# A change to a kernel

A Trainium2 kernel in Tile for eight cores. Each change is traced through the code before it is run; then its result is given, and at the end why.

## The inputs

From the reference program:

~~~python
kernel_name = 'mk_conv_preact_d1_conv_nchw512_a931c7'
_drawn_inputs = setup_float32
def setup_float32(seed: int = 0):
    np.random.seed(seed)
    _w = jnp.asarray
    def _rec_inputs():
        import jax
        import jax.numpy as jnp
        _gk = jax.random.key(0)
        x = -7.109e-05 + 0.9999 * jax.random.normal(jax.random.fold_in(_gk, 1), (8, 512, 128, 128), jnp.float32)
        return x
    x = _rec_inputs()
    def _L0_conv_setup():
        import jax, jax.numpy as jnp
        import numpy as np
        GROUPS = 32
        C = 512
        CG = C // GROUPS
        B, H, W = (8, 128, 128)
        EPS = 1e-05
        def _gn(x, w, b):
            m = jnp.mean(x, axis=(2, 3), keepdims=True)
            v = jnp.mean((x - m) ** 2, axis=(2, 3), keepdims=True)
            xn = (x - m) * jax.lax.rsqrt(v + EPS)
            return xn * w[None, :, None, None] + b[None, :, None, None]
        def _conv1x1(x, w, b):
            return jnp.einsum('nchw,oc->nohw', x, w) + b[None, :, None, None]
        key = jax.random.key(0)
        ks = jax.random.split(key, 12)
        s = lambda k, shape: jax.random.normal(k, shape, dtype=jnp.float32) * 0.05
        return {'x': jax.random.normal(ks[0], (B, C, H, W), dtype=jnp.float32), 'w_cc': s(ks[1], (CG, 2 * CG)), 'b_cc': s(ks[2], (CG,)), 'gn1_w': jnp.ones((CG,), jnp.float32), 'gn1_b': jnp.zeros((CG,), jnp.float32), 'w_s1': s(ks[3], (CG, CG)), 'b_s1': s(ks[4], (CG,)), 'w_ph': s(ks[5], (CG, CG)), 'b_ph': s(ks[6], (CG,)), 'w_pw': s(ks[7], (CG, CG)), 'b_pw': s(ks[8], (CG,)), 'w_s3': s(ks[9], (CG, CG, 3, 3)), 'b_s3': s(ks[10], (CG,)), 'gn2_w': jnp.ones((CG,), jnp.float32), 'gn2_b': jnp.zeros((CG,), jnp.float32)}
    _L0_conv_all = _L0_conv_setup()
    _L0_conv_in = {k: v for k, v in _L0_conv_all.items() if k in ('w_cc', 'b_cc', 'gn1_w', 'gn1_b', 'w_s1', 'b_s1', 'w_ph', 'b_ph', 'w_pw', 'b_pw', 'w_s3', 'b_s3', 'gn2_w', 'gn2_b', )}
    del _L0_conv_all
    return {
        "x": x,
        "L0_conv_w_cc": _L0_conv_in["w_cc"],
        "L0_conv_b_cc": _L0_conv_in["b_cc"],
        "L0_conv_gn1_w": _L0_conv_in["gn1_w"],
        "L0_conv_gn1_b": _L0_conv_in["gn1_b"],
        "L0_conv_w_s1": _L0_conv_in["w_s1"],
        "L0_conv_b_s1": _L0_conv_in["b_s1"],
        "L0_conv_w_ph": _L0_conv_in["w_ph"],
        "L0_conv_b_ph": _L0_conv_in["b_ph"],
        "L0_conv_w_pw": _L0_conv_in["w_pw"],
        "L0_conv_b_pw": _L0_conv_in["b_pw"],
        "L0_conv_w_s3": _L0_conv_in["w_s3"],
        "L0_conv_b_s3": _L0_conv_in["b_s3"],
        "L0_conv_gn2_w": _L0_conv_in["gn2_w"],
        "L0_conv_gn2_b": _L0_conv_in["gn2_b"],
    }
def setup_float32(seed=0):
    import zlib
    import numpy as np
    out = dict(_drawn_inputs(seed))
    spreads = {'L0_conv_gn1_w': (1.0, 0.2),
     'L0_conv_gn1_b': (0.0, 0.8),
     'L0_conv_gn2_w': (1.0, 0.6),
     'L0_conv_gn2_b': (0.0, 0.8)}
    factors = {'L0_conv_w_s1': 22.983,
     'L0_conv_b_s1': 8.0,
     'L0_conv_w_ph': 8.0,
     'L0_conv_b_ph': 8.0,
     'L0_conv_w_pw': 8.0,
     'L0_conv_b_pw': 8.0,
     'L0_conv_b_s3': 64.0}
    for name, (base, spread) in spreads.items():
        noise = np.random.default_rng([zlib.crc32(name.encode()), seed]).standard_normal(out[name].shape)
        drawn = base * np.exp(spread * noise) if base else spread * noise
        out[name] = jnp.asarray(drawn.astype(out[name].dtype))
    for name, factor in factors.items():
        out[name] = (out[name] * factor).astype(out[name].dtype)
    return out
def setup_inputs():
    return {k: jnp.asarray(v).astype(jnp.bfloat16) for k, v in setup_float32(0).items()}
~~~

## The kernel

This version passes the check below.

~~~python
import numpy as np
from concourse import mybir
import concourse.bass as bass
from concourse.replica_groups import get_dma_mask_from_physical, logical_to_physical_core_id
BF = mybir.dt.bfloat16
F32 = mybir.dt.float32
ALU = mybir.AluOpType
ACTF = mybir.ActivationFunctionType
AX = mybir.AxisListType
STEPS = 35
ROOT = 11
SLOTS = 3
GROUPS = 256
NPIX = 16384
EPS = 1e-5
assert 7 * STEPS + ROOT == GROUPS
def input_shard_spec():
    return {}
def _low_bit(mask):
    return mask & -mask
def _tables():
    p = np.arange(128)
    rb, c = p // 16, p % 16
    same = (rb[:, None] == np.arange(8)[None, :]).astype(np.float32)
    dn = (rb[:, None] + 1 == np.arange(8)[None, :]).astype(np.float32)
    up = (rb[:, None] - 1 == np.arange(8)[None, :]).astype(np.float32)
    mask = np.concatenate([same, dn, up], 1)
    avg_all = np.full((128, 128), 1.0 / (128 * 2048), np.float32)
    avg_ch = (c[:, None] == c[None, :]).astype(np.float32) / 8.0
    rep = np.zeros((128, 128), np.float32)
    rep[:16] = (np.arange(16)[:, None] == c[None, :])
    return np.concatenate([mask, avg_all, avg_ch, rep], 1).astype(np.float32)
def kernel(tc, ins, outs):
    nc = tc.nc
    x, out = ins["x"], outs[0]
    xv = x[:, :, :, :].rearrange("b (g c) (s r q) w -> (b g) r c s (q w)", c=16, r=8, q=2)
    ov = out[:, :, :, :].rearrange("b (g c) (s r q) w -> (b g) r c s (q w)", c=16, r=8, q=2)
    pid_sp = nc.sync.partition_id()
    pid_act = nc.scalar.partition_id()
    sync_dep = mybir.DependencyInfo(mybir.DependencyClass.Sync, mybir.DependencyReason.DATA)
    tab = nc.inline_tensor(_tables(), "tab")
    from contextlib import ExitStack
    with ExitStack() as es:
        const = es.enter_context(tc.tile_pool(name="const", bufs=1))
        work = es.enter_context(tc.tile_pool(name="work", bufs=2))
        small = es.enter_context(tc.tile_pool(name="small", bufs=4))
        ypool = es.enter_context(tc.tile_pool(name="yp", bufs=3, space=bass.MemoryType.PSUM))
        ppool = es.enter_context(tc.tile_pool(name="pp", bufs=1, space=bass.MemoryType.PSUM))
        qpool = es.enter_context(tc.tile_pool(name="pq", bufs=1, space=bass.MemoryType.PSUM))
        NX = 9
        xts = [const.tile([128, 16, 128], BF, name=f"xt{i}") for i in range(NX)]
        def load(k):
            xt = xts[k % NX]
            src = xv[bass.ds((pid_act * STEPS + (ROOT - 1 - k + GROUPS)) % GROUPS, 1)]
            nc.scalar.dma_start(out=xt[:].rearrange("p (s q) w -> p s (q w)", q=2), in_=src.rearrange("g r c s f -> (g r) c s f"),
                                **({"cond": (pid_act != 0)} if k >= ROOT else {}))
        def flat(t):
            return t[:].rearrange("p h w -> p (h w)")
        def mat(ap):
            return ap.rearrange("p r o -> p (r o)")
        load(0)
        warmup = const.tile([128, 512], BF, name="warmup")
        nc.vector.memset(warmup[:], 0.0)
        def param(n):
            return ins["L0_conv_" + n]
        wT = const.tile([16, 2, 16], BF, name="wT")
        nc.sync.dma_start(out=wT[:, 0], in_=param("w_ph")[:, :].rearrange("o j -> j o"))
        nc.sync.dma_start(out=wT[:, 1], in_=param("w_pw")[:, :].rearrange("o j -> j o"))
        w1 = const.tile([16, 16], BF, name="w1")
        nc.gpsimd.dma_start(out=w1[:], in_=param("w_s1")[:, :])
        b1 = const.tile([16, 1], BF, name="b1")
        nc.gpsimd.dma_start(out=b1[:], in_=param("b_s1")[:].rearrange("(c o) -> c o", o=1))
        vb = const.tile([128, 5], BF, name="vb")
        for i, n in enumerate(["b_ph", "b_pw", "gn1_b", "gn2_w", "gn2_b"]):
            nc.gpsimd.dma_start(out=vb[:, i:i + 1], in_=param(n)[:].rearrange("(r c o) -> r c o", r=1, o=1).to_broadcast([8, 16, 1]))
        w3c = const.tile([16, 16, 9], BF, name="w3c")
        nc.sync.dma_start(out=w3c[:], in_=param("w_s3")[:, :, :, :].rearrange("o c a b -> c o (a b)"))
        T = const.tile([128, 24 + 3 * 128], F32, name="T")
        nc.sync.dma_start(out=T[:], in_=tab[:, :])
        mask, avg_all, avg_ch = T[:, 0:24], T[:, 24:152], T[:, 152:280]
        w3b = const.tile([128, 16, 9], BF, name="w3b")
        rep = const.tile([16, 128], BF, name="rep")
        mhalf = const.tile([128, 1], F32, name="mhalf")
        nc.vector.memset(mhalf[:], -0.5)
        epst = const.tile([128, 2], F32, name="epst")
        nc.vector.memset(epst[:, 0:1], 0.0)
        nc.vector.memset(epst[:, 1:2], EPS)
        warm = const.tile([128, 1], F32, name="warm")
        nc.scalar.activation(warm[:], mhalf[:], ACTF.Sigmoid)
        load(1)
        w1r = const.tile([16, 8, 16], BF, name="w1r")
        wTr = const.tile([16, 2, 8, 16], BF, name="wTr")
        comp = const.tile([128, 34], F32, name="comp")
        vec = const.tile([128, 5], F32, name="vec")
        whc = const.tile([128, 32], F32, name="whc")
        wh = const.tile([128, 8, 16], BF, name="wh")
        ww = const.tile([128, 8, 16], BF, name="ww")
        pb = const.tile([128, 2], F32, name="pb")
        cw = const.tile([128, 1], F32, name="cw")
        gn2w, gn2b = vec[:, 3:4], vec[:, 4:5]
        def gate_weights_mm():
            nc.vector.tensor_copy(w1r[:], w1[:].rearrange("k (r c) -> k r c", r=1).to_broadcast([16, 8, 16]))
            nc.vector.tensor_copy(wTr[:], wT[:].rearrange("k s (r o) -> k s r o", r=1).to_broadcast([16, 2, 8, 16]))
            pc = qpool.tile([128, 512], F32, name="pq")
            nc.tensor.matmul(pc[:, 0:32], mat(w1r[:]), wT[:].rearrange("k s o -> k (s o)"), start=True, stop=True)
            for s in range(2):
                nc.tensor.matmul(pc[:, 32 + s:33 + s], mat(wTr[:, s]), b1[:], start=True, stop=True)
            nc.vector.tensor_copy(rep[:], T[0:16, 280:408])
            nc.tensor.matmul(pc[:, 64:208], rep[:], w3c[:].rearrange("c o t -> c (o t)"), start=True, stop=True)
            return pc
        def gate_weights(pc):
            nc.vector.tensor_copy(comp[:], pc[:, 0:34])
            nc.vector.tensor_scalar(whc[:], comp[:, 0:32], 1.0 / 128, None, ALU.mult)
            nc.vector.tensor_copy(ww[:], whc[:, 16:32].rearrange("p (r o) -> p r o", r=1).to_broadcast([128, 8, 16]))
            same3 = mask[:, 0:8].rearrange("p (r o) -> p r o", o=1).to_broadcast([128, 8, 16])
            nc.vector.tensor_tensor(wh[:], whc[:, 0:16].rearrange("p (r o) -> p r o", r=1).to_broadcast([128, 8, 16]), same3, ALU.mult)
        def biases():
            nc.vector.tensor_copy(vec[:], vb[:])
            nc.vector.tensor_tensor(pb[:], comp[:, 32:34], vec[:, 0:2], ALU.add)
        def channel_weight():
            nc.scalar.activation(cw[:], vec[:, 2:3], ACTF.Sigmoid)
        wown = const.tile([128, 3, 8, 16], BF, name="wown")
        wadj = [const.tile([128, 3, 8, 16], BF, name=f"wadj{q}") for q in range(2)]
        wcor = [const.tile([128, 3, 2, 16], BF, name=f"wcor{q}") for q in range(2)]
        t1 = [const.tile([128, 3, 8, 16], F32, name=f"t1{q}") for q in range(2)]
        t2 = [const.tile([128, 3, 8, 16], F32, name=f"t2{q}") for q in range(2)]
        def taps(a, n):
            return w3b[:, :, 3 * a:3 * a + 3].rearrange("p (r o) b -> p b r o", r=1).to_broadcast([128, 3, n, 16])
        def band(i):
            return mask[:, 8 * i:8 * i + 8].rearrange("p (b r o) -> p b r o", b=1, o=1).to_broadcast([128, 3, 8, 16])
        def conv_weights(pc):
            nc.vector.tensor_copy(w3b[:].rearrange("p o t -> p (o t)"), pc[:, 64:208])
            nc.vector.tensor_tensor(wown[:], taps(1, 8), band(0), ALU.mult)
        def conv_weights_adjacent(eng, q):
            eng.tensor_tensor(t1[q][:], taps(2 - 2 * q, 8), band(0), ALU.mult)
            eng.tensor_tensor(t2[q][:], taps(2 * q, 8), band(1 + q), ALU.mult)
            eng.tensor_tensor(wadj[q][:], t1[q][:], t2[q][:], ALU.add)
            eng.memset(wcor[q][:], 0.0)
            eng.tensor_tensor(wcor[q][:, :, q:q + 1, :], taps(2 * q, 1),
                              mask[:, 7 - 7 * q:8 - 7 * q].rearrange("p (b r o) -> p b r o", b=1, r=1).to_broadcast([128, 3, 1, 16]), ALU.mult)
        def warm_pe(n):
            y = ypool.tile([128, 2, 4, 128], F32, name="y")
            for _ in range(n):
                nc.tensor.matmul(y[:, 0], warmup[:, 0:128], warmup[:], start=True, stop=True)
        NSX = 2
        sxs = [const.tile([128, 16, 132], BF, name=f"sx{i}") for i in range(NSX)]
        for t in sxs:
            nc.vector.memset(t[:, :, 0:2], 0.0)
            nc.vector.memset(t[:, :, 130:132], 0.0)
        slots = [[const.tile([128, 2048], BF, name=f"slot{i}_{r}") for r in range(7)] for i in range(SLOTS)]
        all_slots = [t[:] for s in slots for t in s]
        cc = es.enter_context(tc.collective(replica_groups=[list(range(8))], shared_outs=all_slots, sems=SLOTS * 8 + 1))
        recv = [cc.sems[7 * i:7 * i + 7] for i in range(SLOTS)]
        cred = cc.sems[7 * SLOTS:8 * SLOTS]
        sig = cc.sems[8 * SLOTS]
        stores = []
        def pairs(ap):
            return ap.rearrange("p (s q) w -> p q s w", q=2)
        def store(i, tile_ap):
            d = nc.sync.dma_start(out=ov[i], in_=tile_ap.rearrange("p (s f) -> p s f", s=8), cond=(pid_sp == 0))
            if len(stores) >= 4:
                tc.add_manual_dep(d.ins, stores[-4].ins.name, sync_dep, reason="keep the queues short for the signals")
            stores.append(d)
        class Group:
            def __init__(self, k):
                self.x = xts[k % NX]
        live = [Group(k) for k in range(STEPS)]
        def halve(k):
            g = live[k]
            g.h1 = work.tile([128, 16, 64], F32, name="h1")
            (nc.gpsimd if k else nc.vector).tensor_tensor(g.h1[:], g.x[:, :, 0:64], g.x[:, :, 64:128], ALU.add)
        def square(k):
            g = live[k]
            g.st = small.tile([128, 2], F32, name="st")
            junk = work.tile([128, 2048], BF, name="junk", bufs=1)
            nc.scalar.activation(junk[:], flat(g.x), ACTF.Square, accum_out=g.st[:, 1:2])
        def rowsum(k):
            g = live[k]
            g.rows = small.tile([128, 16], F32, name="rows")
            nc.vector.tensor_reduce(g.rows[:], g.h1[:], AX.X, ALU.add)
            nc.vector.tensor_reduce(g.st[:, 0:1], g.rows[:], AX.X, ALU.add)
        def stats_mm(k, pp):
            g = live[k]
            g.pp = pp
            nc.tensor.matmul(pp[:, 144:146], avg_all, g.st[:], start=True, stop=True)
        def stats_var(k):
            g = live[k]
            g.me = small.tile([128, 2], F32, name="me")
            nc.vector.tensor_tensor(g.me[:], g.pp[:, 144:146], epst[:], ALU.add)
            var = small.tile([128, 1], F32, name="var")
            nc.vector.scalar_tensor_tensor(var[:], g.me[:, 0:1], g.me[:, 0:1], g.me[:, 1:2], ALU.mult, ALU.subtract, reverse1=True)
            g.rs = small.tile([128, 1], F32, name="rs")
            nc.gpsimd.tensor_tensor(g.rs[:], var[:], mhalf[:], ALU.pow)
            g.m128 = small.tile([128, 1], F32, name="m128")
            nc.vector.tensor_scalar(g.m128[:], g.me[:, 0:1], 128.0, None, ALU.mult)
        def normalise(k):
            g = live[k]
            g.xn = work.tile([128, 16, 128], BF, name="xn", bufs=3)
            nc.vector.tensor_scalar(flat(g.xn), flat(g.x), g.me[:, 0:1], g.rs[:], ALU.subtract, ALU.mult)
        def normalise_rows(k):
            g = live[k]
            g.rowsn = small.tile([128, 16], BF, name="rowsn")
            nc.vector.tensor_scalar(g.rowsn[:], g.rows[:], g.m128[:], g.rs[:], ALU.subtract, ALU.mult)
        def gate_mm(k, pp):
            g = live[k]
            g.pg = pp
            for j in range(16):
                nc.tensor.matmul(pp[:, 0:128], mat(ww[:]), g.xn[:, j, :], start=(j == 0), stop=(j == 15))
            nc.tensor.matmul(pp[:, 128:144], mat(wh[:]), g.rowsn[:], start=True, stop=True)
        def gates(k):
            g = live[k]
            g.pw = small.tile([128, 128], BF, name="pw")
            nc.scalar.activation(g.pw[:], g.pg[:, 0:128], ACTF.Sigmoid, bias=pb[:, 1:2])
            g.ph = small.tile([128, 16, 2], BF, name="ph")
            nc.scalar.activation(g.ph[:], g.pg[:, 128:144].rearrange("p (h t) -> p h t", t=1).to_broadcast([128, 16, 2]),
                                 ACTF.Sigmoid, bias=pb[:, 0:1])
        def gate_w(k, r=slice(0, 16)):
            g = live[k]
            if r.start == 0:
                g.sx1 = work.tile([128, 16, 128], BF, name="sx1")
            n = r.stop - r.start
            nc.vector.tensor_tensor(g.sx1[:, r, :], g.xn[:, r, :], g.pw[:].rearrange("p (r w) -> p r w", r=1).to_broadcast([128, n, 128]), ALU.mult)
        def gate_h(k, r=slice(0, 16)):
            g = live[k]
            g.sx = sxs[k % NSX]
            n = r.stop - r.start
            nc.vector.tensor_tensor(g.sx[:, r, 2:130].rearrange("p h (w t) -> p h w t", t=2),
                                    g.sx1[:, r, :].rearrange("p h (w t) -> p h w t", t=2),
                                    g.ph[:, r, :].rearrange("p h (w t) -> p h w t", w=1).to_broadcast([128, n, 64, 2]), ALU.mult)
        def weigh(k):
            g = live[k]
            g.xc = work.tile([128, 16, 128], BF, name="xc")
            nc.scalar.activation(flat(g.xc), flat(g.xn), ACTF.Identity, scale=cw[:])
        def mains(k, h):
            g = live[k]
            if h == 0:
                g.y = []
                g.bst = small.tile([128, 4, 6], F32, name="bst")
            y = ypool.tile([128, 2, 4, 128], F32, name="y")
            g.y.append(y)
            src = pairs(g.sx[:, 8 * h:8 * h + 8, :])
            for i in range(2):
                for q in range(2):
                    p, W = (1 - q, wadj[q]) if i else (q, wown)
                    for b in range(3):
                        nc.tensor.matmul(y[:, q], mat(W[:, b]), src[:, p, :, 1 + b:129 + b], start=(i == 0 and b == 0), stop=(i == 1 and b == 2))
                        yield
        def corners(k, h):
            g = live[k]
            y = g.y[h]
            src = pairs(g.sx[:])
            for b in range(3):
                for q in range(2):
                    lo, hi = (max(4 * h, 1), 4 * h + 4) if q == 0 else (4 * h, min(4 * h + 4, 7))
                    d = 2 * q - 1
                    K = slice(96, 128) if q == 0 else slice(0, 32)
                    M = slice(0, 32) if q == 0 else slice(96, 128)
                    nc.tensor.matmul(y[M, q, lo - 4 * h:hi - 4 * h, :], wcor[q][K, b].rearrange("p r o -> p (r o)"),
                                     src[K, 1 - q, lo + d:hi + d, 1 + b:129 + b], start=False, stop=True, skip_group_check=True)
        def conv_stats(k, h):
            g = live[k]
            for q in range(2):
                nc.vector.bn_stats(g.bst[:, 2 * h + q, :], g.y[h][:, q].rearrange("p s w -> p (s w)"))
        def conv_aggr(k):
            g = live[k]
            g.mv = small.tile([128, 2], F32, name="mv")
            nc.vector.bn_aggr(g.mv[:], g.bst[:].rearrange("p a b -> p (a b)"))
            nc.vector.scalar_tensor_tensor(g.mv[:, 1:2], g.mv[:, 0:1], g.mv[:, 0:1], g.mv[:, 1:2], ALU.mult, ALU.add)
        def conv_mm(k):
            g = live[k]
            g.pq = qpool.tile([128, 512], F32, name="pq")
            nc.tensor.matmul(g.pq[:, 0:2], avg_ch, g.mv[:], start=True, stop=True)
        def conv_scale(k):
            g = live[k]
            me2 = small.tile([128, 2], F32, name="me2")
            nc.vector.tensor_tensor(me2[:], g.pq[:, 0:2], epst[:], ALU.add)
            var2 = small.tile([128, 1], F32, name="var2")
            nc.vector.scalar_tensor_tensor(var2[:], me2[:, 0:1], me2[:, 0:1], me2[:, 1:2], ALU.mult, ALU.subtract, reverse1=True)
            rs2 = small.tile([128, 1], F32, name="rs2")
            nc.gpsimd.tensor_tensor(rs2[:], var2[:], mhalf[:], ALU.pow)
            g.me2, g.rs2 = me2, rs2
        def conv_shift(k):
            g = live[k]
            g.a2 = small.tile([128, 1], F32, name="a2")
            nc.vector.tensor_scalar(g.a2[:], g.rs2[:], gn2w, None, ALU.mult)
            g.b2 = small.tile([128, 1], F32, name="b2")
            nc.vector.scalar_tensor_tensor(g.b2[:], g.me2[:, 0:1], g.a2[:], gn2b, ALU.mult, ALU.subtract, reverse1=True)
        def spatial(k, h):
            g = live[k]
            if h == 0:
                g.s = work.tile([128, 16, 128], BF, name="s")
                g.res = work.tile([128, 2048], BF, name="res", bufs=3)
            nc.scalar.activation(pairs(g.s[:, 8 * h:8 * h + 8, :]), g.y[h][:], ACTF.Sigmoid, bias=g.b2[:], scale=g.a2[:])
        def product(k, h):
            g = live[k]
            r = slice(8 * h, 8 * h + 8)
            nc.vector.tensor_tensor(g.s[:, r, :], g.s[:, r, :], g.xc[:, r, :], ALU.mult)
        def residual(k, h):
            g = live[k]
            r, f = slice(8 * h, 8 * h + 8), slice(1024 * h, 1024 * h + 1024)
            (nc.gpsimd if k else nc.vector).tensor_tensor(g.res[:, f], flat(g.s)[:, f], flat(g.x)[:, f], ALU.add)
        def send(k):
            g = live[k]
            res = g.res
            sk = slots[k % SLOTS]
            for arm in tc.SwitchCoreId([mybir.EngineType.Pool], n=128):
                rank = arm.logical % 8
                root = arm.logical - rank
                rp = logical_to_physical_core_id(root)
                if rank:
                    if k >= SLOTS:
                        cc.wait_inc(cred[k % SLOTS], 1, block_collective=True)
                    cc.remote_dma(sk[rank - 1][:], res[:], remote_sem=recv[k % SLOTS][rank - 1], pid=rp % 8,
                                  routing_id=arm.pa.rid, dma_engine_mask=get_dma_mask_from_physical(int(arm), rp))
                else:
                    peers = [logical_to_physical_core_id(root + r) for r in range(1, 8)]
                    if k == 0:
                        cc.wait_entry_barrier(synchronizes=all_slots)
                    if k >= SLOTS:
                        for i, p in enumerate(peers):
                            cc.remote_sem_update(cred[k % SLOTS], pid=p % 8, routing_id=arm.pa.rid,
                                                 dma_engine_mask=_low_bit(get_dma_mask_from_physical(rp, p)),
                                                 release=[sk[i][:]], local_sem=sig)
                        cc.wait_inc(sig, 7, block_collective=True)
                    for i, p in enumerate(peers):
                        cc.wait_inc(recv[k % SLOTS][i], get_dma_mask_from_physical(p, rp).bit_count(), acquire=[sk[i][:]])
            if k < ROOT:
                store(ROOT - 1 - k, res[:])
            for r in range(7):
                store((r + 1) * STEPS + ROOT - 1 - k, sk[r][:])
        lo, hi, both = slice(0, 8), slice(8, 16), slice(0, 16)
        def step(k):
            def on(f, j, *args):
                if 0 <= j < STEPS:
                    f(j, *args)
            on(conv_stats, k - 1, 1)
            on(normalise_rows, k + 1)
            on(conv_aggr, k - 1)
            on(normalise, k + 1)
            on(weigh, k)
            on(square, k + 2)
            if NX - 2 <= k + 6 < STEPS:
                load(k + 6)
            m0 = mains(k, 0) if k < STEPS else iter(())
            for _ in range(8):
                next(m0, None)
            on(conv_mm, k - 1)
            for _ in m0:
                pass
            on(conv_scale, k - 1)
            on(rowsum, k + 2)
            on(conv_shift, k - 1)
            on(corners, k, 0)
            on(conv_stats, k, 0)
            pp = ppool.tile([128, 512], F32, name="pp") if k + 1 < STEPS else None
            on(gate_mm, k + 1, pp)
            on(stats_mm, k + 2, pp)
            on(spatial, k - 1, 0)
            on(gates, k + 1)
            on(spatial, k - 1, 1)
            on(halve, k + 3)
            on(product, k - 1, 0)
            if k == 1:
                on(residual, k - 1, 0)
                on(product, k - 1, 1)
                on(residual, k - 1, 1)
                on(send, k - 1)
            on(stats_var, k + 2)
            if k > 1:
                on(residual, k - 1, 0)
            on(gate_w, k + 1)
            on(gate_h, k + 1)
            if k < STEPS:
                for _ in mains(k, 1):
                    pass
            on(corners, k, 1)
            if k > 1:
                on(product, k - 1, 1)
                on(residual, k - 1, 1)
                on(send, k - 1)
        def fill():
            warm_pe(7)
            pc = gate_weights_mm()
            warm_pe(3)
            halve(0)
            square(0)
            halve(1)
            square(1)
            rowsum(0)
            pp = ppool.tile([128, 512], F32, name="pp")
            stats_mm(0, pp)
            warm_pe(3)
            gate_weights(pc)
            stats_var(0)
            conv_weights(pc)
            conv_weights_adjacent(nc.gpsimd, 0)
            conv_weights_adjacent(nc.gpsimd, 1)
            normalise(0)
            normalise_rows(0)
            biases()
            pp = ppool.tile([128, 512], F32, name="pp")
            gate_mm(0, pp)
            gates(0)
            channel_weight()
            rowsum(1)
            stats_mm(1, pp)
            warm_pe(3)
            square(2)
            gate_w(0, lo)
            gate_h(0, lo)
            gate_w(0, hi)
            gate_h(0, hi)
            for _ in mains(0, 0):
                pass
            corners(0, 0)
            stats_var(1)
            normalise(1)
            normalise_rows(1)
            weigh(0)
            halve(2)
            m1 = mains(0, 1)
            for _ in range(6):
                next(m1)
            pp = ppool.tile([128, 512], F32, name="pp")
            gate_mm(1, pp)
            for _ in m1:
                pass
            conv_stats(0, 0)
            gates(1)
            rowsum(2)
            stats_mm(2, pp)
            corners(0, 1)
            gate_w(1)
            gate_h(1)
            stats_var(2)
            halve(3)
        for k in range(2, NX - 2):
            load(k)
        E = mybir.EngineType
        with tc.manual_schedule(engines={E.PE, E.DVE, E.Activation, E.Pool}):
            fill()
            for k in range(1, STEPS + 1):
                step(k)
~~~

## The check

Each version is built for the chip and then run in the instruction-level simulator with its race detector on. The run must end, and the outputs must be finite and agree with the reference within bounds. A version can fail by a data race, a semaphore race, a deadlock, NaN or inf, wrong values, a read of memory that it has not written, or a refusal by the build. The simulator fills memory that was never written with NaN and refuses most reads of bytes that still belong to an earlier tile. Tile gives a tile its slot at its first write; tiles of one tag take their slots in the order in which the code first writes them, while other ready work may be reordered; a deadlock over slots is found when the kernel is built.

## Change 1, to the kernel above

~~~diff
--- before.py
+++ after.py
@@ -9,7 +9,7 @@
 AX = mybir.AxisListType
 STEPS = 35
 ROOT = 11
-SLOTS = 3
+SLOTS = 4
 GROUPS = 256
 NPIX = 16384
 EPS = 1e-5
@@ -47,7 +47,7 @@
         ypool = es.enter_context(tc.tile_pool(name="yp", bufs=3, space=bass.MemoryType.PSUM))
         ppool = es.enter_context(tc.tile_pool(name="pp", bufs=1, space=bass.MemoryType.PSUM))
         qpool = es.enter_context(tc.tile_pool(name="pq", bufs=1, space=bass.MemoryType.PSUM))
-        NX = 9
+        NX = 7
         xts = [const.tile([128, 16, 128], BF, name=f"xt{i}") for i in range(NX)]
         def load(k):
             xt = xts[k % NX]
@@ -122,8 +122,8 @@
         wown = const.tile([128, 3, 8, 16], BF, name="wown")
         wadj = [const.tile([128, 3, 8, 16], BF, name=f"wadj{q}") for q in range(2)]
         wcor = [const.tile([128, 3, 2, 16], BF, name=f"wcor{q}") for q in range(2)]
-        t1 = [const.tile([128, 3, 8, 16], F32, name=f"t1{q}") for q in range(2)]
-        t2 = [const.tile([128, 3, 8, 16], F32, name=f"t2{q}") for q in range(2)]
+        t1 = [const.tile([128, 3, 8, 16], BF, name=f"t1{q}") for q in range(2)]
+        t2 = [const.tile([128, 3, 8, 16], BF, name=f"t2{q}") for q in range(2)]
         def taps(a, n):
             return w3b[:, :, 3 * a:3 * a + 3].rearrange("p (r o) b -> p b r o", r=1).to_broadcast([128, 3, n, 16])
         def band(i):
@@ -167,7 +167,7 @@
         live = [Group(k) for k in range(STEPS)]
         def halve(k):
             g = live[k]
-            g.h1 = work.tile([128, 16, 64], F32, name="h1")
+            g.h1 = work.tile([128, 16, 64], F32, name="h1", bufs=1)
             (nc.gpsimd if k else nc.vector).tensor_tensor(g.h1[:], g.x[:, :, 0:64], g.x[:, :, 64:128], ALU.add)
         def square(k):
             g = live[k]
@@ -195,7 +195,7 @@
             nc.vector.tensor_scalar(g.m128[:], g.me[:, 0:1], 128.0, None, ALU.mult)
         def normalise(k):
             g = live[k]
-            g.xn = work.tile([128, 16, 128], BF, name="xn", bufs=3)
+            g.xn = work.tile([128, 16, 128], BF, name="xn")
             nc.vector.tensor_scalar(flat(g.xn), flat(g.x), g.me[:, 0:1], g.rs[:], ALU.subtract, ALU.mult)
         def normalise_rows(k):
             g = live[k]
@@ -217,7 +217,7 @@
         def gate_w(k, r=slice(0, 16)):
             g = live[k]
             if r.start == 0:
-                g.sx1 = work.tile([128, 16, 128], BF, name="sx1")
+                g.sx1 = work.tile([128, 16, 128], BF, name="sx1", bufs=1)
             n = r.stop - r.start
             nc.vector.tensor_tensor(g.sx1[:, r, :], g.xn[:, r, :], g.pw[:].rearrange("p (r w) -> p r w", r=1).to_broadcast([128, n, 128]), ALU.mult)
         def gate_h(k, r=slice(0, 16)):
@@ -289,7 +289,7 @@
             g = live[k]
             if h == 0:
                 g.s = work.tile([128, 16, 128], BF, name="s")
-                g.res = work.tile([128, 2048], BF, name="res", bufs=3)
+                g.res = work.tile([128, 2048], BF, name="res")
             nc.scalar.activation(pairs(g.s[:, 8 * h:8 * h + 8, :]), g.y[h][:], ACTF.Sigmoid, bias=g.b2[:], scale=g.a2[:])
         def product(k, h):
             g = live[k]
@@ -316,11 +316,14 @@
                     peers = [logical_to_physical_core_id(root + r) for r in range(1, 8)]
                     if k == 0:
                         cc.wait_entry_barrier(synchronizes=all_slots)
+                    if k > SLOTS:
+                        cc.wait_inc(sig, 7, block_collective=True)
                     if k >= SLOTS:
                         for i, p in enumerate(peers):
                             cc.remote_sem_update(cred[k % SLOTS], pid=p % 8, routing_id=arm.pa.rid,
                                                  dma_engine_mask=_low_bit(get_dma_mask_from_physical(rp, p)),
                                                  release=[sk[i][:]], local_sem=sig)
+                    if k == STEPS - 1:
                         cc.wait_inc(sig, 7, block_collective=True)
                     for i, p in enumerate(peers):
                         cc.wait_inc(recv[k % SLOTS][i], get_dma_mask_from_physical(p, rp).bit_count(), acquire=[sk[i][:]])
@@ -339,8 +342,8 @@
             on(normalise, k + 1)
             on(weigh, k)
             on(square, k + 2)
-            if NX - 2 <= k + 6 < STEPS:
-                load(k + 6)
+            if k + NX - 3 < STEPS:
+                load(k + NX - 3)
             m0 = mains(k, 0) if k < STEPS else iter(())
             for _ in range(8):
                 next(m0, None)
~~~

### Trace

**1. The hunks.**
- `SLOTS = 4`: seven more 4096-byte receive tiles. The collective's semaphore count becomes 33, and every `k % SLOTS` index changes.
- `NX = 7`: two fewer `xt` buffers. It changes `load`, `Group.x`, the preload `range(2, NX - 2)` and the load in `step`.
- `t1`, `t2` become BF.
- `h1` gets `bufs=1` (was 2), `xn` 2 (was 3), `sx1` 1 (was 2), `res` 2 (was 3).
- Root arm of `send`: the wait on `sig` moves to before the next batch of credits, with an extra one at `k == STEPS - 1`.
- `step`: `load(k + NX - 3)`, that is `load(k + 4)`, replaces `load(k + 6)`.

**2. Space.** Does it still fit? Bytes per partition, with small tiles padded to 32:
- `xt` 28672, slots 28 × 4096 = 114688, `sx` 8448, `t1` and `t2` 4 × 768 = 3072, `wown`/`wadj`/`wcor` 768 + 1536 + 384, `T` 1632, `warmup` 1024.
- Remaining constants: `wT` 64, `w3c` 288, `w3b` 288, `rep` 256, `w1r` 256, `wTr` 512, `comp` 160, `whc` 128, `wh` 256, `ww` 256, and nine of 32 = 288. That is 2752.
- `const` comes to 162976.
- `work`: `h1` 4096, `junk` 4096, `xn` 8192, `sx1` 4096, `xc` 8192, `s` 8192, `res` 8192, so 45056.
- `small`: 864 per set (`pw` 256, `bst` 96, `rows` 64, `ph` 64, twelve of 32), times 4 = 3456.

The total is 211488. The Trainium skill's SBUF page leaves about 208 KiB, about 212,800 bytes here, after the descriptor scratch. The margin is about 1.3 KB. The old total was 210464, so growth is 1024. It fits, narrowly.

**3. Semaphore indices.** `recv` takes `cc.sems[7*i:7*i+7]` for i = 0..3, indices 0..27. `cred` is 28..31 and `sig` is 32. The allocation `SLOTS * 8 + 1` is 33, so there is no overlap.

**4. The x ring.** `load(0)`, `load(1)`, then `range(2, 5)` loads 2, 3, 4. Step 1 loads 5, step 15 loads 19, step 30 loads 34, and step 31 would give 35, which `< STEPS` stops. Every group is loaded once. `fill` reads up to x3 (`halve(3)`). Step k reads up to x(k+3) in `halve(k + 3)`, and x(k+3) was loaded at step k-1, traced before.

What does `load(k + 4)` overwrite? The buffer of group k-3. Its last reader is `residual(k-3, 1)`, traced in step k-2. So the write follows the reader in code, and Tile orders the pair. On core 0 loads from k = 11 are conditional. By then k = 0..10 has filled all seven buffers, so the skipped loads leave finite old data. `if k < ROOT` keeps those results from being stored.

**5. `h1` with one buffer.** `fill` writes `halve(0)`, `halve(1)` and only then `rowsum(0)`. Is that a slot deadlock? `halve(0)` is on VectorE and `halve(1)` on GpSimd (`nc.gpsimd if k else nc.vector`). The second needs h1(0) released, so it needs `rowsum(0)` on VectorE.

VectorE runs `halve(0)` and then `rowsum(0)`, with no VectorE instruction between them. Before them stand the copies in `gate_weights_mm`, fed by DMAs issued before any GpSimd `halve`. `rowsum(0)` also touches `st`, first written by `square(0)` on ScalarE, which needs only x0. Nothing on that path needs `halve(1)`, so GpSimd merely waits. The order held is per engine, and these are two engines. The pow in `stats_var(0)` stands behind `halve(1)` on GpSimd, but VectorE needs it only after `rowsum(0)`.

Later, `halve(2)` follows `rowsum(1)`, `halve(3)` follows `rowsum(2)`, and in step k `rowsum(k + 2)` precedes `halve(k + 3)`. VectorE reaches `rowsum(k + 2)` without needing a GpSimd instruction behind that `halve`: `conv_shift` comes after `rowsum`, and its pow precedes `halve`. No cycle.

**6. `xn` with two buffers.** Step k writes xn(k+1) before `weigh(k)` reads xn(k). Two are live. xn(k+1) takes the slot of xn(k-1), last read by `weigh(k-1)` in step k-1. Step 1's xn(2) needs xn(0), whose `weigh(0)` is in `fill` ahead of it. Two suffice.

**7. `sx1` with one buffer.** `gate_w(0, lo)`, `gate_h(0, lo)`, `gate_w(0, hi)` and `gate_h(0, hi)` use one tile. `gate_w(1)` comes after. All writers and readers are on VectorE in that order, and only `gate_h` reads it, so the slot is free each time.

**8. `res` with two buffers.** `residual(k, 0)` needs res(k-2) free: its `remote_dma` on a peer, or its store on the root. `send(k-2)` precedes `residual(k)` on GpSimd, so the transfer has been issued. The root's store of res(k-2) stands behind the stores of group k-3, whose arrivals the root awaited in `send(k-3)`. Neither needs anything later on GpSimd.

**9. BF `t1`, `t2`.** Does rounding change weights? `taps` is BF and `band` is 0 or 1, so the products are exact. Bands 0 and 1+q never overlap in one element, so each sum has a zero term. `wadj` was already BF, so values are unchanged. `wown` is already written BF from a BF and an F32 operand, and GpSimd touches only SBUF here.

**10. The `sig` count.** Batches of seven updates go out at k = 4..34, which is 31. Waits: `k > SLOTS` gives k = 5..34, 30 of them, and `k == STEPS - 1` gives one. That is 31 in all.
- k = 4: no wait, batch A goes out.
- k = 5: wait 7 for A, then batch B.
- k = 34: wait for batch 33, send, wait for its own.

Can two batches meet one wait? The wait stands before the next batch in the same arm, so at most seven increments are outstanding. None remains at the end.

**11. Credits and arrivals.** Can a second increment of `cred[0]` reach a peer before it consumed the first? The first goes at k = 4 and the second at k = 8. The root reaches k = 8 only after `recv` of k = 7 from every peer, and a peer sends group 4, after its wait on `cred[0]`, before group 7. So it cannot. `recv[0]` works likewise: the peer's group 8 needs the credit of k = 8, sent after the root's wait for group 4.

Does dropping the wait between credits and `recv` uncover a slot? Each update still carries `release=[sk[i][:]]`, covering the stores of group k-4, and the peer writes only after `cred`. The dropped wait concerned only the completion of the sending side.

**12. A cycle between cores.** The root in `send(k)` waits for arrivals k. Peers need credit k, which the root sent just before, and their own result k. A peer's `load(k + 4)` needs `residual(k-3)`, behind `send(k-4)`, behind credit k-4. These dependences point to lower groups or, within group k, to what comes before, so there is no cycle.

**13. Weighing.** No fault followed from any step. The riskiest new access is the write of `halve(1)` into the single `h1` buffer before `rowsum(0)` in code. It is closed by `(nc.gpsimd if k else nc.vector)`, which leaves VectorE free to reach `rowsum(0)`. The next risk is the space margin of about 1.3 KB, then the deferred `sig` wait, which balances at 31. The forecast is that the version passes. If not, a build-time slot deadlock or lack of space would come first.

Verdict before the run: it passes the check (chance of passing: 82 in 100).

### Result

The version passed the check.

## Why change 1 passed

A near version read memory that it had not written, or went out of bounds:

~~~text
concourse.bass_interp.WorkerFailure: Worker process crashed during simulation: 6 (exit code 1)
Worker 6 raised RuntimeError: Attempt to read data for sbuf tensor xt5_121 (id: 11) accessed memory that's uninitialized
~~~

From that version to this one:

~~~diff
--- before.py
+++ after.py
@@ -343,6 +343,6 @@
             on(weigh, k)
             on(square, k + 2)
-            if NX - 2 <= k + 6 < STEPS:
-                load(k + 6)
+            if k + NX - 3 < STEPS:
+                load(k + NX - 3)
             m0 = mains(k, 0) if k < STEPS else iter(())
             for _ in range(8):
~~~

Cutting `NX` from 9 to 7 shortens the preload, `range(2, NX - 2)`, to groups 2, 3 and 4; with `load(0)` and `load(1)`, groups 0 to 4 are present before `step(1)`. The loads in `step` must therefore begin at group 5. `if k + NX - 3 < STEPS:` with `load(k + NX - 3)` does that: step 1 loads 5, step 2 loads 6, step 30 loads 34. Step k reads at most group k+3, through `halve(k + 3)`, which step k-1 loaded (for k = 1, the preload).

The near version keeps `if NX - 2 <= k + 6 < STEPS:` and `load(k + 6)`. With `NX` at 7, step 1 loads group 7 into buffer 0, and groups 5 and 6 are never loaded. The first write to buffer 5 would be `load(12)` in step 6, while `halve(5)` stands in step 2. The message says `xt5_121` was read while "uninitialized". It does not name the reader; `halve(5)` is likely. In the kernel before the change, `NX` was 9, the preload ended at group 6, and `load(k + 6)` in step 1 continued with group 7. The rule, that a buffer must be written before it is read, comes from the checker and its message; the counts come from the code.

On a chip. No chip run of this version is shown, and a pass in the simulator leaves that open.

The trace in hindsight. The forecast was right. Step 4 decided it, with "Step 1 loads 5" and "Every group is loaded once".

Steps 8, 11 and 12 share a false fact.
- Step 8: "whose arrivals the root awaited in `send(k-3)`".
- Step 11: "only after `recv` of k = 7 from every peer".
- Step 12: "The root in `send(k)` waits for arrivals k".

The `recv` waits lack `block_collective=True`, so they hold no engine themselves; the stores reading `sk[i]` wait. What spaces the credits is `release=[sk[i][:]]`: the next credit follows the stores of the group that filled the slot, and that group was sent after its own credit was consumed.

The pass settles the space and single-buffer doubts for the build and simulator.

To carry over. When a change shortens a ring of load buffers, list the groups the preload covers and the first group the steady loop loads, and check that they meet with no gap before the first read.
